# Biased cross-attention followed by a top-two mixture of eight GELU experts

A Trainium2 kernel in raw Bass, and a series of changes to it. Each change is traced through the code, then its result is given.

Raw engine queues run a software pipeline over 16 token tiles: `turn(i)` for `i` from -4 to 17 works on six stages of different tiles, which `stages(i)` names. Each tile goes through layer norm, query projection, scores against 154 keys, softmax, value product, output projection and routing, and its rows are scattered into per-expert lists in `xlist`. Meanwhile 32 weight units stream through four `stage` slots, and each is split into a high half (`w_hi`) and a low half (`w_lo0` to `w_lo3`) inside `wts`, whose bytes hold attention operands until the last units arrive. A second phase then runs 39 list blocks through the expert layers and adds the results to the output. Nothing is ordered automatically: every dependence between engines, PSUM bank sharing included, rests on a counted semaphore.

## The inputs

The reference program's inputs, by name, type and shape:

~~~text
x: float32 [2, 1024, 256]
ctx_1024: float32 [2, 154, 256]
L0_xattn_Wq: float32 [256, 256]
L0_xattn_bq: float32 [256]
L0_xattn_Wkv: float32 [256, 512]
L0_xattn_bkv: float32 [512]
L0_xattn_Wo: float32 [256, 256]
L0_xattn_bo: float32 [256]
L0_ffn_Wg: float32 [256, 8]
L0_ffn_bg: float32 [8]
L0_ffn_W1: float32 [8, 256, 1024]
L0_ffn_b1: float32 [8, 1024]
L0_ffn_W2: float32 [8, 1024, 256]
L0_ffn_b2: float32 [8, 256]
~~~

## The kernel

This version passes the check below. Parts that the changes do not touch are left out, as marked.

~~~python
import math
from contextlib import ExitStack
import numpy as np
import concourse.bass as bass
from concourse import mybir
P = 128
B, NQ, NK, D = 2, 1024, 154, 256
H, DH = 16, 16
E, F = 8, 1024
NT = B * NQ // P
DC = D // P
FC = F // P
NP = H // 2
KW = 160
EXT = 2 * P
LIST = B * NQ + P
NBLK = (2 * B * NQ - E) // P + E
SPARE = NBLK - 2 * B * NQ // P
XROWS = E * LIST + SPARE * P
ROW = 2 * D + 8
UNITS = E * 4
FIRST, LAST = -4, NT + 2
GROUPS = [(0, 3), (3, 3), (6, 2), (8, 3), (11, 3), (14, 2)]
NG = len(GROUPS)
NS = 5
NSTAGE = 4
EPS = 1e-5
KINK = NQ - NK
SX, SW = 2.0**8, 2.0**8
SCALE = 1 / math.sqrt(DH)
SQ, SK = 2.0**6 * SCALE, 2.0**8
S_SCORE = 2.0**14
S_ROW = 2.0**6
S_H = 2.0**6
SLOPES = [2.0 ** (-8.0 * (h + 1) / H) for h in range(H)]
R_BIAS, R_MAX, R_END = 48, 50, 64
C_ID = 0
C_IOTA = C_ID + P
C_BLK = C_IOTA + E
C_HALF = C_BLK + NBLK
C_MINUS = C_HALF + 1
C_MASK = C_MINUS + 1
C_SLOPE = C_MASK + 4
C_LE = C_SLOPE + NK
C_ROW = C_LE + E * E
C_END = C_ROW + 1
H_ID, H_TRI, H_ONE = 0, P, 2 * P
H_BASE, H_SMALL = 3 * P, 3 * P + E
H_END = H_SMALL + P
N_KEYS = 352
K_END = 2 * N_KEYS + NP * 3 * P
A_WK, A_BK, A_BQ = 0, 512, 514
A_CTX, A_END = 770, 770 + DC * B * EXT
A_ONE = A_CTX + DC * EXT
V_W, V_B, V_CTX, V_END = 0, 512, 768, 768 + DC * B * P
O_W, O_WG, O_BG, O_B1, O_BO = 0, 512, 528, 536, 600
O_END = O_BO + D
# ... lines 58 to 102 left out
    def rows(w):
        return w.reshape(DC, P, -1).transpose(1, 0, 2).reshape(P, -1)
    def by_head(w):
        return w.reshape(-1, NP, 2, DH).transpose(0, 2, 3, 1).reshape(w.shape[0], D)
    def spread(v):
        return np.broadcast_to(v.reshape(1, -1), (P, v.size))
# ... lines 109 to 112 left out
    def by_key(keys):
        return keys.reshape(B, -1, DC, P).transpose(3, 0, 2, 1).reshape(P, -1)
# ... lines 115 to 128 left out
def program(nc, x, w1, w2, bias2, pack_a, wq, pack_v, pack_o, b_qk, c32_in, c16_in, kink_in, ids_in, q_rows, k_row, out):
    f32, f16, i32, u32 = mybir.dt.float32, mybir.dt.float16, mybir.dt.int32, mybir.dt.uint32
    ALU = mybir.AluOpType
    ACT = mybir.ActivationFunctionType
    AX = mybir.AxisListType
    ds = bass.ds
    xlist = nc.dram_tensor("xlist", [XROWS, ROW // 2], i32, kind="Internal").ap()
    kd = nc.dram_tensor("kd", [2, R_MAX, NP, B, NK], f16, kind="Internal").ap()
    qd = nc.dram_tensor("qd", [4, 2, R_END, NP, P], f16, kind="Internal").ap()
    md = nc.dram_tensor("md", [2, P, 32], f16, kind="Internal").ap()
    out_rows = out.rearrange("b n d -> (b n) d")
    x_rows = x.rearrange("b n d -> (b n) d")
    with ExitStack() as ctx:
        def sb(name, shape, dt):
            return ctx.enter_context(nc.sbuf_tensor(name, shape, dt))
        def sem(name):
            return ctx.enter_context(nc.semaphore(name))
# ... lines 146 to 167 left out
        def words(n):
            at[0] += n
            assert at[0] <= 11616
            return area[:, at[0] - n:at[0]]
# ... lines 172 to 214 left out
        def region(e, half):
            return wts[:, e, 2 * half:2 * half + 2, :].rearrange("p a k -> p (a k)").bitcast(f32)
# ... lines 217 to 237 left out
        vt = ptt_w[:, 0:3 * H * 17].rearrange("p (s h d) -> p s h d", s=3, h=H)
        ps = ctx.enter_context(nc.psum_tensor("ps", [P, 8, 512], f32))
        o_ps, q_ps, misc = ps[:, 5, :], ps[:, 6, :], ps[:, 7, :]
        h_ps = [[ps[:, 2 * n + m, :] for m in range(2)] for n in range(2)]
        y_ps = [ps[:, 4, :], ps[:, 5, :]]
        xT_ps = [ps[:, 6, :].bitcast(f16)[:, 0:512], ps[:, 7, :].bitcast(f16)[:, 0:512]]
        S = {n: sem(n) for n in """c_in c16_in a_in0 a_in1 wq_in v_in o_in bqk_in kink_in q_init z_kk z_vv z_vt z_pad z_nb z_cum padid list_init
            fold_d wkb_d bks_d k_ps kb_ps k32_d k_hi k_lo kb_d kb_hi kb_lo kd_w0 kd_w1 kk_init kk_in0 kk_in1 v_ps vt_d v_done
            x_in0 x_in1 x_in2 x_in3 x_in4 x_in5 x_in6 x_in7 x2_out
            w_stage0 w_stage1 w_stage2 w_stage3 w_hi w_lo0 w_lo1 w_lo2 w_lo3 bo_up bo_hi bo_lo
            st1_d mv1_d ve1_d rstd1 shift1 xn_d xnT_ps xnT_d q_ps q_hi q_lo qd_w0 qd_w1 qd_w2 qd_w3 q_in0 q_in1 q_in2 q_in3
            s_ps mx_d nb_d nbT_d md_w0 md_w1 m_in0 m_in1 m_in2 m_in3 st_ps p_done pv_d oe_d otr_ps rec_d o_norm oT_ps oT_d pr_ps x2_d
            st2_d mv2_d ve2_d rstd2 shift2 xn2_d xs_hi xs_lo x2T_ps x2T_d lg_ps lg_d m8_d mi_d nm_d e8_d oh_d sel_d
            cum_d rk_ps ohr_d pos_d gates tail_d scat0 scat1
            cnt_ps sched sched_done n_done pads b2_in
            xt_in0 xt_in1 xt_in2 xt_in3 xT_ps_d xT_done h_ps_d h_done hh_hi hh_lo y_ps_d yb_d wa_d wb_d ex_d y_done added apart""".split()}
        s = type("Sems", (), S)
        def wait(eng, semaphore, value):
            if not isinstance(value, int) or value > 0:
                eng.wait_ge(semaphore, value)
        def wait_alone(eng, semaphore, value):
            if not isinstance(value, int):
                eng.wait_ge(semaphore, value).then_inc(s.apart, 1)
            elif value > 0:
                eng.wait_ge(semaphore, value)
        def stages(i):
            return [i + n if 0 <= i + n < NT else None for n in (4, 3, 2, 0, -1, -2)]
        def first_row(t):
            return (t % B) * NQ + (t // B) * P
        def kink_of(t):
            n = t // B - (NQ // P - 2)
            return n if n >= 0 else None
        def weight_units(i):
            if i in (14, 16):
                return [UNITS - 4 + i - 14, UNITS - 3 + i - 14]
            if not -2 <= i < 14:
                return []
            before = [1 if j in (5, 8, 11, 14) else 2 for j in range(i + 2)]
            count = 1 if i + 2 in (5, 8, 11, 14) else 2
            return list(range(sum(before), sum(before) + count))
        def unit_place(u, lo):
            e, second, n = u // 4, u % 4 // 2, u % 2
            if second:
                return wts[:, e, 2:4, :].rearrange("p a k -> p (a k)")[:, n * 2048:(n + 1) * 2048].rearrange(
                    "p (c s d) -> p c s d", c=4, s=2)[:, :, lo, :]
            return wts[:, e, lo, n * 1024:(n + 1) * 1024].rearrange("p (c k) -> p c k", c=4)
        def staged(u):
            return stage[:, u % NSTAGE, :].rearrange("p (c k) -> p c k", c=4)
        def per_block(t, slot):
            return 16 * (t // 4) if isinstance(t, int) else 4 * (t - slot)
        def experts(eng, t, n):
            first = max(t, 0) if isinstance(t, int) else t
            n = min(t + n, NBLK) - first if isinstance(t, int) else n
            _, values = nc.values_load_multi_w_load_instructions(sched_i[0:1, 1, ds(first, n)], engines=[eng.engine],
                                                                 min_val=0, max_val=E - 1,
                                                                 skip_runtime_bounds_check_because="the schedule holds no more than E - 1")
            return [None] * (first - t if isinstance(t, int) else 0) + list(values)
        def blocks(step, eng, first, ahead=None, size=4):
            def group(t, n, slot):
                known = None if ahead is None else experts(eng, t, n + ahead)
                for k in range(n):
                    step(t + k, (slot + k) % 4, *([] if ahead is None else [known[k:]]))
# ... lines 300 to 313 left out
        def _(sp):
            def load_x(t):
                if t >= 8:
                    sp.wait_ge(s.x2_out, 16 * (t - 7))
                    sp.wait_ge(s.xn2_d, t - 7)
                sp.dma_start(xr[:, t % 8, :], x_rows[ds(first_row(t), P), :]).then_inc(S[f"x_in{t % 8}"], 16)
            def store(t):
                sp.wait_ge(s.x2_d, t + 1)
                wait(sp, s.x2_out, 16 * t)
                sp.dma_start(out_rows[ds(first_row(t), P), :], xr[:, t % 8, :]).then_inc(s.x2_out, 16)
            def load_w(u):
                e, second, n, place = u // 4, u % 4 // 2, u % 2, u % NSTAGE
                wait(sp, S[f"w_lo{place}"], u // NSTAGE)
                if second:
                    sp.dma_start(staged(u), w2[e, n * 512:(n + 1) * 512, :].rearrange("(c p) d -> p c d", p=P)).then_inc(S[f"w_stage{place}"], 16)
                else:
                    sp.dma_start(stage[:, place, :], w1[e, n * P:(n + 1) * P, :]).then_inc(S[f"w_stage{place}"], 16)
            def write_q(t):
                k = t % 4
# ... lines 333 to 339 left out
            def q_init_or_read(t):
                if t >= 4:
                    sp.wait_ge(S[f"q_in{t % 4}"], 16 * (t // 4))
            def read_q(t):
                k = t % 4
                sp.wait_ge(S[f"qd_w{k}"], 48 * (t // 4 + 1))
                sp.wait_ge(s.q_init, 16)
                if t >= 4:
                    sp.wait_ge(s.st_ps, NS * (t - 3))
                sp.dma_start(qs[:, k, :, :], qd[k].rearrange("h r n t -> (h r) n t")).then_inc(S[f"q_in{k}"], 16)
            def write_m(t):
                sp.wait_ge(s.nbT_d, t + 1)
                if t >= 2:
                    sp.wait_ge(S[f"m_in{(t - 2) % 4}"], 16 * ((t - 2) // 4 + 1))
                sp.dma_start(md[t % 2], nbT[:, t % 2, :]).then_inc(S[f"md_w{t % 2}"], 16)
            def read_m(t):
                sp.wait_ge(S[f"md_w{t % 2}"], 16 * (t // 2 + 1))
                src = md[t % 2].rearrange("(j h n) t -> h n j t", j=4, h=4)[0:2]
                sp.dma_start(qs[R_MAX:R_MAX + 65:64, t % 4, :, :].rearrange("p n (j t) -> p n j t", j=4), src).then_inc(S[f"m_in{t % 4}"], 16)
# ... lines 359 to 386 left out
            for b in range(B):
                sp.wait_ge(S[f"kd_w{b}"], 80)
                for hh in range(2):
                    cols = slice(hh * KW, hh * KW + NK)
                    sp.dma_start(kk[64 * hh:64 * hh + R_MAX, b, :, cols], kd[hh, :, :, b, :]).then_inc(S[f"kk_in{b}"], 16)
                if b == 0:
                    read_q(0)
# ... lines 394 to 397 left out
            def turn(i):
                f1, f2, sc, mt, b1, b2 = stages(i)
                if 0 <= i + 1 < NT:
                    read_m(i + 1)
                if b2 is not None:
                    store(b2)
                if 4 <= i + 5 < NT:
                    load_x(i + 5)
                if f2 is not None and f2 > 0:
                    write_q(f2)
                    read_q(f2)
                for u in weight_units(i + 1) if i > -3 else []:
                    load_w(u)
                if sc is not None:
                    write_m(sc)
                if i == 2:
                    sp.dma_start(kinks[:], kink_in).then_inc(s.kink_in, 16)
                if 3 <= i < 3 + SPARE:
                    sp.wait_ge(s.padid, 1)
                    n = i - 3
                    sp.dma_start(xlist[E * LIST + n * P:E * LIST + (n + 1) * P, :], pad_rows[:].bitcast(i32)).then_inc(s.list_init, 16)
                if i == NT - 1:
                    sp.wait_ge(s.st_ps, NS * NT)
                    sp.dma_start(b2bc, bias2.rearrange("(o e) d -> o (e d)", o=1).to_broadcast([P, E * D])).then_inc(s.b2_in, 16)
            for i in range(FIRST, LAST):
                turn(i)
            sp.wait_ge(s.list_init, 16 * SPARE)
            pad_lists(sp, range(0, E // 2))
            sp.wait_ge(s.scat0, 16 * NT)
            sp.wait_ge(s.scat1, 16 * NT)
            sp.wait_ge(s.pads, 16 * E)
            sp.wait_ge(s.sched_done, 1)
            def load_block(t, slot):
                _, (r,) = nc.values_load_multi_w_load_instructions(sched_i[0:1, 0, ds(t, 1)], engines=[sp.engine], min_val=0, max_val=XROWS - P,
                                                                   skip_runtime_bounds_check_because="a block of a list or of the spare rows")
                wait_alone(sp, s.xT_ps_d, t - 3)
                wait_alone(sp, s.ex_d, t - 3)
                sp.dma_start(block_rows[slot].bitcast(i32), xlist[ds(r, P), :]).then_inc(S[f"xt_in{slot}"], 16)
# ... lines 436 to 438 left out
        def _(pool):
# ... lines 440 to 446 left out
            def pad_ids():
                pool.wait_ge(s.c16_in, 32)
                pool.wait_ge(s.z_pad, 1)
                pool.tensor_copy(pad_rows[:, 2 * D:2 * D + 2].bitcast(i32), ids[:, NT:NT + 1]).then_inc(s.padid, 1)
            def rstd(t, mv, rs, ready, done, shifted):
                pool.wait_ge(ready, t + 1)
                pool.tensor_tensor(rs[:, 1:2], rs[:, 0:1], c32[:, C_HALF:C_HALF + 1], ALU.pow).then_inc(done, 1)
                pool.wait_ge(done, t + 1)
                pool.tensor_scalar(rs[:, 2:3], mv[:, 0:1], rs[:, 1:2], -1.0, ALU.mult, ALU.mult).then_inc(shifted, 1)
            def chosen(t):
                pool.wait_ge(s.oh_d, t + 1)
# ... lines 458 to 462 left out
            def weights_of(t, q):
                words_ = rows[:, q, 2 * D:ROW]
                z, zsum = e8[:, 1:2], small[:, 1:2]
                pool.tensor_copy(words_[:, 0:2].bitcast(i32), ids[:, t:t + 1]).then_inc(s.tail_d, 1)
                pool.wait_ge(s.e8_d, t + 1)
                pool.tensor_scalar(small[:, 2:3], zsum, 1e-8, 1.0, ALU.mult, ALU.add).then_inc(s.gates, 1)
                pool.wait_ge(s.mi_d, t + 1)
                pool.tensor_copy(words_[:, 2:4].bitcast(f32), mi[:, 0:1]).then_inc(s.tail_d, 1)
                pool.wait_ge(s.gates, 4 * t + 1)
                pool.tensor_tensor(small[:, 3:4], small[:, 2:3], z, ALU.add).then_inc(s.gates, 1)
                pool.wait_ge(s.gates, 4 * t + 2)
                pool.tensor_tensor(small[:, 4:5], small[:, 3:4], c32[:, C_MINUS:C_MINUS + 1], ALU.pow).then_inc(s.gates, 1)
                pool.wait_ge(s.gates, 4 * t + 3)
                pool.tensor_tensor(words_[:, 6:8].bitcast(f32), small[:, 4:5], z, ALU.mult).then_inc(s.gates, 1)
                pool.wait_ge(s.gates, 4 * t + 4)
                pool.tensor_tensor(words_[:, 4:6].bitcast(f32), small[:, 4:5], words_[:, 6:8].bitcast(f32), ALU.subtract).then_inc(s.tail_d, 1)
            def rows_lo(t, q):
                pool.wait_ge(s.xs_hi, t + 1)
                pool.tensor_tensor(rows[:, q, D:2 * D], xn2[:], rows[:, q, 0:D], ALU.subtract).then_inc(s.xs_lo, 1)
            def dispatch(t, q):
                pool.wait_ge(s.xs_lo, t + 1)
                pool.wait_ge(s.tail_d, 3 * (t + 1))
                pool.wait_ge(s.pos_d, t + 1)
                for c in range(2):
                    pool.indirect_dma_start(
                        out=xlist, out_offset=bass.IndirectOffsetOnAxis(ap=pos[:, q, c:c + 1], axis=0),
                        in_=rows[:, q, :].bitcast(i32), in_offset=None).then_inc(S[f"scat{q}"], 16)
            def turn(i):
                f1, f2, sc, mt, b1, b2 = stages(i)
                if b2 is not None and b2 > 0:
                    dispatch(b2 - 1, (b2 - 1) % 2)
                if b2 is not None:
                    rows_lo(b2, b2 % 2)
                    chosen(b2)
                if f1 is not None:
                    rstd(f1, mv1, rs1, s.ve1_d, s.rstd1, s.shift1)
                if b2 is not None:
                    weights_of(b2, b2 % 2)
                if b1 is not None:
                    rstd(b1, mv2, rs2, s.ve2_d, s.rstd2, s.shift2)
                if i == -2:
                    pad_ids()
            for i in range(FIRST, LAST):
                turn(i)
            dispatch(NT - 1, (NT - 1) % 2)
            pool.wait_ge(s.x2_out, 16 * NT)
            def add_block(t, slot):
                wait_alone(pool, s.y_done, t + 1)
# ... lines 511 to 518 left out
        def _(act):
            def split_w_hi(u):
                act.wait_ge(S[f"w_stage{u % NSTAGE}"], 16 * (u // NSTAGE + 1))
                if u == UNITS - 4:
                    act.wait_ge(s.q_lo, NT)
                    for t in (NT - 2, NT - 1):
                        act.wait_ge(S[f"qd_w{t % 4}"], 48 * (t // 4 + 1))
                if u == UNITS - 2:
                    act.wait_ge(s.pv_d, 4 * NT)
                if u == 4 * (E - 2):
                    act.wait_ge(s.v_done, 10)
                nc.scalar.activation(unit_place(u, 0), staged(u), ACT.Copy, scale=SW).then_inc(s.w_hi, 1)
            def exps(t, k):
                act.wait_ge(s.st_ps, NS * t + k + 1)
                wait(act, s.pv_d, 4 * (t - 1) + k)
                dst = ptt[:, t % 2, :] if k == 0 else ptu[:, k - 1, :]
                nc.scalar.activation(dst, ps[:, 3 + (NS * t + k) % 2, :], ACT.Exp, scale=1.0 / S_SCORE).then_inc(s.p_done, 1)
            def values():
                act.wait_ge(s.z_vv, 1)
                for n in range(3 * B):
                    r, b = n // B, n % B
                    act.wait_ge(s.vt_d, n + 1)
                    even, odd = (vt[:, n % 3].rearrange("p (n h) d -> p n h d", h=2)[:, :, hh, :] for hh in range(2))
                    to = vv[:, b].rearrange("p (n h) k d -> p n h k d", h=2)
                    m = [c32[:, C_MASK + j:C_MASK + j + 1] for j in range(4)]
                    if r == 0:
                        nc.scalar.copy(to[:, :, 0, 0, 0:17], even).then_inc(s.v_done, 1)
                    elif r == 1:
                        nc.scalar.activation(to[:, :, 0, 1, 0:17], even, ACT.Copy, scale=m[0]).then_inc(s.v_done, 1)
                        nc.scalar.activation(to[:, :, 1, 0, 0:17], odd, ACT.Copy, scale=m[1]).then_inc(s.v_done, 1)
                    else:
                        for par in range(2):
                            nc.scalar.activation(to[:, par::2, 1, 1, 0:17], odd[:, par::2], ACT.Copy, scale=m[2 + par]).then_inc(s.v_done, 1)
            def turn(i):
                f1, f2, sc, mt, b1, b2 = stages(i)
                units = weight_units(i)
                if b2 is not None:
                    normed2(b2)
                if f2 is not None and f2 > 0:
                    turned(f2)
                if b1 is not None:
                    act.wait_ge(s.pv_d, 4 * b1 + 4)
                    wait(act, s.otr_ps, b1)
                    nc.scalar.copy(o_sb[:], o_ps).then_inc(s.oe_d, 1)
                if f2 is not None and f2 > 0:
                    query(f2)
                if i < -1 and f1 is not None and f1 > 0:
                    normed1(f1)
                if b2 is not None:
                    act.wait_ge(s.x2T_ps, b2 + 1)
                    wait(act, s.lg_ps, b2)
                    nc.scalar.copy(x2T[:], misc[:, 0:D]).then_inc(s.x2T_d, 1)
                    wait(act, S[f"scat{b2 % 2}"], 32 * (b2 // 2))
                    nc.scalar.copy(rows[:, b2 % 2, 0:D], xn2[:]).then_inc(s.xs_hi, 1)
                if mt is not None:
                    exps(mt, 0)
                    exps(mt, 1)
                if b1 is not None:
                    act.wait_ge(s.oT_ps, b1 + 1)
                    wait(act, s.pr_ps, b1)
                    nc.scalar.copy(oT[:], misc[:, 0:D]).then_inc(s.oT_d, 1)
                if mt is not None:
                    exps(mt, 2)
                if b2 is not None:
                    act.wait_ge(s.nm_d, b2 + 1)
                    wait(act, s.tail_d, 3 * b2)
                    nc.scalar.activation(e8[:], m8[:], ACT.Exp, bias=small[:, 0:1], accum_out=small[:, 1:2]).then_inc(s.e8_d, 1)
                if i == -3:
                    values()
                for u in units[0:1]:
                    split_w_hi(u)
                if mt is not None:
                    exps(mt, 3)
                    exps(mt, 4)
                if i >= -1 and f1 is not None:
                    normed1(f1)
                for u in units[1:2]:
                    split_w_hi(u)
            def normed1(t):
                act.wait_ge(s.shift1, t + 1)
                wait(act, s.xnT_ps, t)
                nc.scalar.activation(xn, xr[:, t % 8, :], ACT.Identity, bias=rs1[:, 2:3], scale=rs1[:, 1:2]).then_inc(s.xn_d, 1)
            def normed2(t):
                act.wait_ge(s.shift2, t + 1)
                wait(act, s.x2T_ps, t)
                wait(act, s.xs_lo, t)
                nc.scalar.activation(xn2[:], xr[:, t % 8, :], ACT.Identity, bias=rs2[:, 2:3], scale=rs2[:, 1:2]).then_inc(s.xn2_d, 1)
                act.wait_ge(s.xn2_d, t + 1)
            def turned(t):
                act.wait_ge(s.xnT_ps, t + 1)
                wait(act, s.q_ps, t)
                nc.scalar.copy(xnT, q_ps[:, 0:D]).then_inc(s.xnT_d, 1)
            def query(t):
                act.wait_ge(s.q_ps, t + 1)
                if t >= 2:
                    act.wait_ge(S[f"qd_w{(t - 2) % 4}"], 48 * ((t - 2) // 4 + 1))
                nc.scalar.activation(q16[:, t % 2, 0, :], q_ps[:, D:2 * D], ACT.Copy, scale=SQ).then_inc(s.q_hi, 1)
            normed1(0)
            turned(0)
            for b in range(B):
                act.wait_ge(s.k32_d, 2 * (b + 1))
                nc.scalar.copy(k16[:, b, 0], k32[:, b]).then_inc(s.k_hi, 1)
                act.wait_ge(s.kb_d, b + 1)
                nc.scalar.copy(kb16[:, b, 0], kb32[:, b]).then_inc(s.kb_hi, 1)
                if b == 0:
                    query(0)
                act.wait_ge(s.kb_lo, b + 1)
                for hh in range(2):
                    act.dma_start(kd[hh, R_BIAS:R_MAX, :, b].rearrange("a n k -> n a k"), kb16[hh * NP:(hh + 1) * NP, b]).then_inc(S[f"kd_w{b}"], 16)
            for i in range(FIRST, LAST):
                turn(i)
# ... lines 630 to 633 left out
            def copy_rows(t, par):
                act.wait_ge(s.xT_ps_d, t + 1)
                wait(act, s.h_ps_d, 2 * (t - 1))
                nc.scalar.copy(xT[par], xT_ps[par]).then_inc(s.xT_done, 1)
# ... lines 638 to 646 left out
            def step(t, slot, e):
                if not isinstance(t, int) or t + 2 < NBLK:
                    copy_rows(t + 2, slot % 2)
                if not isinstance(t, int) or 0 <= t + 1 < NBLK:
                    gelu_block(t + 1, e[1], 1 - slot % 2)
            blocks(step, act, -2, 1)
        @block.vector
        def _(dve):
            def norm1(t):
                dve.wait_ge(S[f"x_in{t % 8}"], 16 * (t // 8 + 1))
                dve.bn_stats(st1[:], xr[:, t % 8, :]).then_inc(s.st1_d, 1)
                dve.wait_ge(s.st1_d, t + 1)
                wait(dve, s.xn_d, t)
                dve.bn_aggr(mv1[:], st1[:]).then_inc(s.mv1_d, 1)
                dve.wait_ge(s.mv1_d, t + 1)
                dve.tensor_scalar(rs1[:, 0:1], mv1[:, 1:2], EPS, 1.0, ALU.add, ALU.mult).then_inc(s.ve1_d, 1)
            def query_lo(t):
                dve.wait_ge(s.q_hi, t + 1)
                dve.scalar_tensor_tensor(out=q16[:, t % 2, 1, :], in0=q_ps[:, D:2 * D], scalar=SQ, in1=q16[:, t % 2, 0, :],
                                         op0=ALU.mult, op1=ALU.subtract).then_inc(s.q_lo, 1)
            dve.memset(kk_w.bitcast(u32), 0).then_inc(s.z_kk, 1)
            norm1(0)
            dve.wait_ge(s.a_in0, 16)
            dve.tensor_scalar(bk_s, a_sb[:, A_BK:A_BK + 2], SK, None, ALU.mult).then_inc(s.bks_d, 1)
            dve.tensor_tensor(prod.rearrange("p (c n) -> p c n", c=DC), wk_sb,
                              a_sb[:, A_BQ:A_BQ + D].unsqueeze(1).to_broadcast([P, DC, D]), ALU.mult).then_inc(s.wkb_d, 1)
            dve.wait_ge(s.wkb_d, 1)
            dve.tensor_reduce(wkb.rearrange("p c (h n) -> p (c h) n", h=2), prod.rearrange("p (g d n) -> p g n d", g=4, d=DH),
                              AX.X, ALU.add).then_inc(s.wkb_d, 1)
            dve.wait_ge(s.bqk_in, 16)
            dve.tensor_tensor(fold[:, 0:DH], bk16[:, 0:DH], bk16[:, DH:2 * DH], ALU.mult).then_inc(s.fold_d, 1)
            dve.wait_ge(s.fold_d, 1)
            dve.tensor_reduce(fold[:, DH:DH + 1], fold[:, 0:DH], AX.X, ALU.add).then_inc(s.fold_d, 1)
            dve.wait_ge(s.fold_d, 2)
            dve.tensor_scalar(fold[:, DH + 1:DH + 2], fold[:, DH:DH + 1], S_ROW * SCALE, None, ALU.mult).then_inc(s.fold_d, 1)
            dve.wait_ge(s.fold_d, 3)
            dve.wait_ge(s.c_in, 16)
            dve.tensor_scalar(slope, c32[0:H, C_SLOPE:C_SLOPE + NK], fold[:, DH + 1:DH + 2], None, ALU.add).then_inc(s.fold_d, 1)
            dve.wait_ge(s.bks_d, 1)
            for b in range(B):
                cols = slice(b * NK, (b + 1) * NK)
                for hh in range(2):
                    dve.wait_ge(s.k_ps, 2 * b + hh + 1)
                    dve.tensor_scalar(k32[:, b, hh], ps[:, hh, cols], SK, bk_s[:, hh:hh + 1], ALU.mult, ALU.add).then_inc(s.k32_d, 1)
                dve.wait_ge(s.fold_d, 4)
                dve.wait_ge(s.kb_ps, b + 1)
                dve.scalar_tensor_tensor(out=kb32[:, b], in0=ps[0:H, 2, cols], scalar=S_ROW * SCALE, in1=slope,
                                         op0=ALU.mult, op1=ALU.add).then_inc(s.kb_d, 1)
                dve.wait_ge(s.k_hi, b + 1)
                dve.tensor_tensor(k16[:, b, 1], k32[:, b], k16[:, b, 0], ALU.subtract).then_inc(s.k_lo, 1)
                dve.wait_ge(s.kb_hi, b + 1)
                dve.tensor_tensor(kb16[:, b, 1], kb32[:, b], kb16[:, b, 0], ALU.subtract).then_inc(s.kb_lo, 1)
                if b == 0:
                    query_lo(0)
            def bo_split():
                dve.wait_ge(s.o_in, 16)
                dve.tensor_scalar(bo_row, bo_row, 2.0**7, None, ALU.mult).then_inc(s.bo_up, 1)
                dve.wait_ge(s.bo_up, 1)
                dve.tensor_copy(bo16, bo_row).then_inc(s.bo_hi, 1)
                dve.wait_ge(s.bo_hi, 1)
                dve.scalar_tensor_tensor(out=bo_hl[:], in0=bo16, scalar=c32[0:2, C_ROW:C_ROW + 1], in1=bo_row,
                                         op0=ALU.mult, op1=ALU.add).then_inc(s.bo_lo, 1)
            def split_w_lo(u):
                dve.wait_ge(s.w_hi, u + 1)
                dve.scalar_tensor_tensor(out=unit_place(u, 1), in0=staged(u), scalar=SW, in1=unit_place(u, 0),
                                         op0=ALU.mult, op1=ALU.subtract).then_inc(S[f"w_lo{u % NSTAGE}"], 1)
            def values():
                dve.wait_ge(s.v_in, 16)
                dve.wait_ge(s.z_vt, 1)
                for n in range(3 * B):
                    r, b = n // B, n % B
                    dve.wait_ge(s.v_ps, B * (r + 1))
                    wait(dve, s.v_done, {3: 1, 4: 2, 5: 4}.get(n, 0))
                    dve.tensor_tensor(vt[:, n % 3, :, 0:DH], ps[:, 3 + r, b * D:(b + 1) * D].rearrange("p (h d) -> p h d", h=H),
                                      v_sb[:, V_B:V_B + D].rearrange("p (h d) -> p h d", h=H), ALU.add).then_inc(s.vt_d, 1)
            def maxima(t, g):
                first, n = GROUPS[g]
                dve.wait_ge(s.s_ps, NG * t + g + 1)
                dve.tensor_reduce(mx[:, first:first + n], ps[:, (NG * t + g) % 3, 0:n * KW].rearrange("p (h k) -> p h k", h=n)[:, :, 0:NK],
                                  AX.X, ALU.max).then_inc(s.mx_d, 1)
            def turn(i):
                f1, f2, sc, mt, b1, b2 = stages(i)
                units, earlier = weight_units(i), weight_units(i - 1)
                if b2 is not None and b2 > 0:
                    positions(b2 - 1)
                if i < 0 and f1 is not None and f1 > 0:
                    norm1(f1)
                if sc is not None and i >= 0:
                    for g in range(3):
                        maxima(sc, g)
                if f2 is not None and f2 > 0:
                    query_lo(f2)
# ... lines 739 to 741 left out
                if b1 is not None:
# ... lines 743 to 747 left out
                    dve.tensor_tensor(o32[:].rearrange("p (h d) -> p h d", h=H), ov[:, :, 0:DH],
                                      rec[:].unsqueeze(2).to_broadcast([P, H, DH]), ALU.mult).then_inc(s.o_norm, 1)
                if b2 is not None:
                    dve.wait_ge(s.lg_ps, b2 + 1)
# ... lines 752 to 756 left out
                    dve.wait_ge(s.m8_d, b2 + 1)
                    dve.tensor_scalar(small[:, 0:1], m8[:, 0:1], -1.0, None, ALU.mult).then_inc(s.nm_d, 1)
                    wait(dve, s.tail_d, 3 * b2)
                    dve.max_index(mi[:], m8[:], lg[:]).then_inc(s.mi_d, 1)
                    dve.wait_ge(s.mi_d, b2 + 1)
                    wait(dve, s.sel_d, b2)
                    wait(dve, s.ohr_d, b2)
                    dve.tensor_tensor(oh[:], c32[:, C_IOTA:C_IOTA + E].unsqueeze(1).to_broadcast([P, 2, E]),
                                      mi[:, 0:2].unsqueeze(2).to_broadcast([P, 2, E]), ALU.is_equal).then_inc(s.oh_d, 1)
                if sc is not None:
                    maxima(sc, 3)
                if i >= 0 and f1 is not None:
                    norm1(f1)
                for u in earlier[1:2] if i < NT else []:
                    split_w_lo(u)
                if sc is not None:
                    maxima(sc, 4)
                for u in units[0:1] if i < NT else []:
                    split_w_lo(u)
                if b1 is not None:
                    dve.wait_ge(s.pr_ps, b1 + 1)
                    dve.tensor_tensor(xr[:, b1 % 8, :], misc[:, D:2 * D], xr[:, b1 % 8, :], ALU.add).then_inc(s.x2_d, 1)
                    dve.wait_ge(s.x2_d, b1 + 1)
                    dve.bn_stats(st2[:], xr[:, b1 % 8, :]).then_inc(s.st2_d, 1)
                if sc is not None:
                    maxima(sc, 5)
                if b1 is not None:
                    dve.wait_ge(s.st2_d, b1 + 1)
                    wait(dve, s.xn2_d, b1)
                    dve.bn_aggr(mv2[:], st2[:]).then_inc(s.mv2_d, 1)
                if sc is not None:
                    if sc == 0:
                        dve.wait_ge(s.z_nb, 1)
                    dve.wait_ge(s.mx_d, NG * (sc + 1))
                    dve.tensor_scalar(nb16[:, 0:H].rearrange("q (h n) -> q h n", h=2), mx[:].rearrange("q (n h) -> q h n", h=2), -1.0 / S_SCORE, None,
                                      ALU.mult).then_inc(s.nb_d, 1)
                if b1 is not None:
                    dve.wait_ge(s.mv2_d, b1 + 1)
                    dve.tensor_scalar(rs2[:, 0:1], mv2[:, 1:2], EPS, 1.0 / (SX * SX), ALU.add, ALU.mult).then_inc(s.ve2_d, 1)
                if sc is not None:
                    dve.wait_ge(s.nb_d, sc + 1)
                    wait(dve, S[f"md_w{sc % 2}"], 16 * (sc // 2))
                    dve.transpose(nbT[:, sc % 2, :], nb16[:]).then_inc(s.nbT_d, 1)
                for u in earlier[1:2] + units[0:1] if i >= NT else []:
                    split_w_lo(u)
                if i == -3:
                    values()
                if i == -1:
                    bo_split()
            def positions(t):
                dve.wait_ge(s.rk_ps, t + 1)
                dve.wait_ge(s.oh_d, t + 1)
                dve.tensor_tensor(ohr[:], oh[:], misc[:, 264:264 + E].unsqueeze(1).to_broadcast([P, 2, E]), ALU.mult).then_inc(s.ohr_d, 1)
                dve.wait_ge(s.ohr_d, t + 1)
                wait(dve, S[f"scat{t % 2}"], 32 * (t // 2))
                with nc.allow_low_precision(reason="whole numbers below 2^24"):
                    dve.tensor_reduce(pos[:, t % 2, :], ohr[:], AX.X, ALU.add).then_inc(s.pos_d, 1)
# ... lines 814 to 817 left out
            def then(ins):
                n_sched[0] += 1
                ins.then_inc(s.sched, 1)
                dve.wait_ge(s.sched, n_sched[0])
# ... lines 822 to 840 left out
            dve.scalar_tensor_tensor(out=sched_i[0:1, 0, 0:NBLK], in0=blk[0:1, :], scalar=float(P), in1=gained[0:1, :],
                                     op0=ALU.mult, op1=ALU.add).then_inc(s.sched_done, 1)
            then(dve.tensor_reduce(expert, ended, AX.X, ALU.add))
            then(dve.tensor_scalar(expert, expert, float(E - 1), None, ALU.min))
# ... lines 845 to 847 left out
            def split_h(t, m, par):
                cols = slice(m * 512, (m + 1) * 512)
                dve.wait_ge(s.h_done, 2 * t + m + 1)
                wait(dve, s.y_ps_d, t - 1)
                dve.tensor_scalar(hh_[par][:, 0, cols], h32[par][:, cols], S_H, None, ALU.mult).then_inc(s.hh_hi, 1)
                dve.wait_ge(s.hh_hi, 2 * t + m + 1)
                dve.scalar_tensor_tensor(out=hh_[par][:, 1, cols], in0=h32[par][:, cols], scalar=S_H, in1=hh_[par][:, 0, cols],
                                         op0=ALU.mult, op1=ALU.subtract).then_inc(s.hh_lo, 1)
            def extract(t, slot):
                dve.wait_ge(S[f"xt_in{slot}"], per_block(t, slot) + 16)
                wait(dve, s.y_done, t - 3)
                dve.scalar_tensor_tensor(out=wsel[:, slot, 0:1], in0=pay[slot][:, 1:2], scalar=sched_f[:, 1, ds(t, 1)],
                                         in1=pay[slot][:, 2:3], op0=ALU.is_equal, op1=ALU.mult).then_inc(s.wa_d, 1)
                wait(dve, s.added, 16 * (t - 3))
                dve.tensor_copy(row_id[:, slot:slot + 1], pay[slot][:, 0:1].bitcast(i32)).then_inc(s.wb_d, 1)
                dve.wait_ge(s.wa_d, t + 1)
                dve.tensor_tensor(wsel[:, slot, 1:2], wsel[:, slot, 0:1], pay[slot][:, 3:4], ALU.add).then_inc(s.ex_d, 1)
            def weigh(t, e, slot):
# ... lines 866 to 868 left out
                dve.scalar_tensor_tensor(out=ysb[par][:], in0=y_ps[par][:, 0:D], scalar=1.0 / (S_H * SW), in1=b2bc[:, ds(e * D, D)],
                                         op0=ALU.mult, op1=ALU.add).then_inc(s.yb_d, 1)
                dve.wait_ge(s.yb_d, 2 * t + 1)
                dve.scalar_tensor_tensor(out=ysb[par][:], in0=y_ps[par][:, D:2 * D], scalar=1.0 / (S_H * SW), in1=ysb[par][:],
                                         op0=ALU.mult, op1=ALU.add).then_inc(s.yb_d, 1)
                dve.wait_ge(s.yb_d, 2 * t + 2)
                dve.wait_ge(s.ex_d, t + 1)
                dve.tensor_scalar(ysb[par][:], ysb[par][:], wsel[:, slot, 1:2], None, ALU.mult).then_inc(s.y_done, 1)
            def step(t, slot, e):
                ahead = not isinstance(t, int) or 0 <= t + 1 < NBLK
# ... lines 879 to 888 left out
        def _(pe):
            def mm(out_, lhsT, rhs, start, stop, skip=False):
                return nc.tensor.matmul(out_, lhsT, rhs, start=start, stop=stop, skip_group_check=skip)
            THREE = ((0, 0), (0, 1), (1, 0))
            def turn_normed(t):
                pe.wait_ge(s.xn_d, t + 1)
                wait(pe, s.q_lo, t)
                for c in range(DC):
                    last = nc.tensor.transpose(q_ps[:, c * P:(c + 1) * P], xn[:, c * P:(c + 1) * P], ident)
                last.then_inc(s.xnT_ps, 1)
            def query(t):
                pe.wait_ge(s.xnT_d, t + 1)
                for hh in range(2):
                    for c in range(DC):
                        last = mm(q_ps[:, D + hh * P:D + (hh + 1) * P], wq_sb[:, c, hh * P:(hh + 1) * P], xnT[:, c * P:(c + 1) * P],
                                  c == 0, c == 1)
                last.then_inc(s.q_ps, 1)
            def keys_of(b):
                pe.wait_ge(S[f"a_in{b}"], 16)
                cols = slice(b * NK, (b + 1) * NK)
                for hh in range(2):
                    if b == 1:
                        pe.wait_ge(s.k32_d, hh + 1)
                    for c in range(DC):
                        last = mm(ps[:, hh, cols], wk_sb[:, c, hh * P:(hh + 1) * P], ctxT[:, b, c, 0:NK], c == 0, c == 1)
                    last.then_inc(s.k_ps, 1)
                if b == 0:
                    pe.wait_ge(s.wkb_d, 2)
                else:
                    pe.wait_ge(s.kb_d, 1)
                for c in range(DC):
                    last = mm(ps[0:H, 2, cols], wkb[:, c, :], ctxT[:, b, c, 0:NK], c == 0, c == 1)
                last.then_inc(s.kb_ps, 1)
            keys_of(0)
            pe.wait_ge(s.c_in, 16)
            turn_normed(0)
            pe.wait_ge(s.wq_in, 16)
            query(0)
            keys_of(1)
            def values():
                pe.wait_ge(s.v_in, 16)
                for r in range(3):
                    for b in range(B):
                        for c in range(DC):
                            keys = ctxL[:, b, c, :] if r == 2 else ctxT[:, b, c, r * P:(r + 1) * P]
                            last = mm(ps[:, 3 + r, b * D:(b + 1) * D], keys, wv_sb[:, c, :], c == 0, c == 1)
                        last.then_inc(s.v_ps, 1)
            def diagonal(p, n):
                at_ = 2 * N_KEYS + (3 * p + n) * P
                return kinks[:, at_:at_ + P]
            def scores(t, g):
                b, slot, kink = t % B, t % 4, kink_of(t)
                seq = NG * t + g
                if t == 0 and g == 0:
                    pe.wait_ge(s.kk_init, 32)
                    pe.wait_ge(s.kk_in0, 32)
                    pe.wait_ge(s.kb_d, 2)
                if t == 1 and g == 0:
                    pe.wait_ge(s.kk_in1, 32)
# ... lines 948 to 1009 left out
            def turn(i):
# ... lines 1011 to 1020 left out
                if b2 is not None:
                    pe.wait_ge(s.xn2_d, b2 + 1)
                    wait(pe, s.ohr_d, b2)
                    for c in range(DC):
                        last = nc.tensor.transpose(misc[:, c * P:(c + 1) * P], xn2[:, c * P:(c + 1) * P], ident)
                    last.then_inc(s.x2T_ps, 1)
                if b1 is not None:
                    pe.wait_ge(s.oe_d, b1 + 1)
# ... lines 1029 to 1056 left out
                if b1 is not None:
                    pe.wait_ge(s.oT_d, b1 + 1)
                    if b1 == 0:
                        pe.wait_ge(s.o_in, 16)
                        pe.wait_ge(s.bo_lo, 1)
                        pe.wait_ge(s.c16_in, 32)
                    for c in range(DC):
# ... lines 1064 to 1092 left out
            def turn_rows(t, slot):
                pe.wait_ge(S[f"xt_in{slot}"], per_block(t, slot) + 16)
                wait(pe, s.xT_done, t - 1)
                for n in range(4):
                    last = nc.tensor.transpose(xT_ps[slot % 2][:, n * P:(n + 1) * P], xt[slot][:, n * P:(n + 1) * P], ident16)
                last.then_inc(s.xT_ps_d, 1)
# ... lines 1099 to 1136 left out
_NAMES = ["x", "w1", "w2", "b2", "pack_a", "wq", "pack_v", "pack_o", "b_qk"]
def kernel(**inputs):
# ... lines 1139 to 1143 left out
    for name, a in [(n, given[n]) for n in _NAMES] + list(constants().items()):
        arrays[f"in_{name}"] = a
        args.append(nc.dram_tensor(f"in_{name}", a.shape, mybir.dt.from_np(a.dtype), kind="ExternalInput").ap())
    args.append(nc.dram_tensor("out_0", (B, NQ, D), mybir.dt.float32, kind="ExternalOutput").ap())
# ... lines 1148 to 1151 left out
~~~

## The check

Each version is built for the chip and then run in the instruction-level simulator with its race detector on. The run must end, and the outputs must be finite and agree with the reference within bounds. A version can fail by a data race (a PSUM bank conflict among them), a semaphore race, a deadlock, NaN or inf, wrong values, a read of memory that it has not written, or a refusal by the build. The simulator fills memory that was never written with NaN and refuses most reads of bytes that still belong to an earlier tile.

## Change 1, to the kernel above

~~~diff
--- before.py
+++ after.py
@@ -767,11 +767,11 @@
                     maxima(sc, 3)
                 if i >= 0 and f1 is not None:
                     norm1(f1)
-                for u in earlier[1:2] if i < NT else []:
+                for u in earlier[1:2]:
                     split_w_lo(u)
                 if sc is not None:
                     maxima(sc, 4)
-                for u in units[0:1] if i < NT else []:
+                for u in units[0:1]:
                     split_w_lo(u)
                 if b1 is not None:
                     dve.wait_ge(s.pr_ps, b1 + 1)
@@ -797,8 +797,6 @@
                     dve.wait_ge(s.nb_d, sc + 1)
                     wait(dve, S[f"md_w{sc % 2}"], 16 * (sc // 2))
                     dve.transpose(nbT[:, sc % 2, :], nb16[:]).then_inc(s.nbT_d, 1)
-                for u in earlier[1:2] + units[0:1] if i >= NT else []:
-                    split_w_lo(u)
                 if i == -3:
                     values()
                 if i == -1:
@@ -907,8 +905,6 @@
                 pe.wait_ge(S[f"a_in{b}"], 16)
                 cols = slice(b * NK, (b + 1) * NK)
                 for hh in range(2):
-                    if b == 1:
-                        pe.wait_ge(s.k32_d, hh + 1)
                     for c in range(DC):
                         last = mm(ps[:, hh, cols], wk_sb[:, c, hh * P:(hh + 1) * P], ctxT[:, b, c, 0:NK], c == 0, c == 1)
                     last.then_inc(s.k_ps, 1)
~~~

The change gives `split_w_lo` one position per unit in the Vector `turn` for all `i`, and drops the `k32_d` waits of `keys_of(1)`. Two things are to be checked: whether the `keys_of(1)` matmuls into `ps[:, hh, cols]` start only after the Vector reads of those banks for batch 0, and whether `w_hi` for the last units arrives without Vector work that now follows `split_w_lo`.

In `keys_of(b)` the output `ps[:, hh, cols]` lies in bank `hh` on all 128 partitions: batch 0 fills columns 0 to 153, batch 1 columns 154 to 307. Vector reads the batch 0 columns in the `k32[:, b, hh]` instruction, which raises `k32_d`. PE runs `keys_of(0)`, `turn_normed(0)`, `query(0)`, `keys_of(1)`. From Vector it has waited only for `wkb_d` 2 and, through `xn_d` 1, for the earlier `norm1(0)`. After the `wkb_d` reduce Vector still runs four `fold_d` instructions before it reads bank 0. `a_in1` is a load, and `kb_d` 1 is asked after both `hh` groups.

So PE may write bank 0 while Vector reads it. Disjoint columns do not help: the Trainium skill ("PSUM — Partial Sum Buffer") counts any two engines on one bank and quadrant as a collision. This is a data race at the first `hh` group.

The other place holds. Only units 30 and 31 move, and ACT's turn 16 asks `shift2` 15 and `nm_d` 15, both resting on Vector work that stands before `split_w_lo(30)`.

Verdict: it fails with a data race.

Result: the version failed with a data race.

~~~text
PsumBankConflict: PSUM bank conflict (core 0): PE WRITE(ps) and the earlier DVE READ(ps) both use PSUM bank 0, partitions 0-31, and nothing orders them: the earlier instruction is DVE instruction #12 and engine PE is only synchronized with DVE instructions through #7. Two engines may not access one 2048-byte PSUM bank within the same 32-partition quadrant at the same time, reads included and whether or not their bytes overlap (here partitions 0-127 on DVE and 0-127 on PE): the bank is one single-ported RAM per partition and the hardware does not arbitrate. On trn2 the NEFF runs to completion and NRT reports TRAINIUM_NC_ERROR_TYPE_PSUM_COLLISION (NRT_EXEC_COMPLETED_WITH_ERR, code 1004), a colliding read can return corrupted data and a colliding Activation or DVE write is mostly dropped; measured for every pairing of a PE write, an Activation read or write and a DVE read or write in one block, clean across quadrants and across banks. Order the two with a semaphore wait, or put them on different banks. (neuron-cc's scheduler fences such pairs, in a pass concourse does not run; Tile serializes the accesses to each PSUM bank.)
[cut]
~~~

## Change 2, to the kernel above

~~~diff
--- before.py
+++ after.py
@@ -767,11 +767,11 @@
                     maxima(sc, 3)
                 if i >= 0 and f1 is not None:
                     norm1(f1)
-                for u in earlier[1:2] if i < NT else []:
+                for u in earlier[1:2]:
                     split_w_lo(u)
                 if sc is not None:
                     maxima(sc, 4)
-                for u in units[0:1] if i < NT else []:
+                for u in units[0:1]:
                     split_w_lo(u)
                 if b1 is not None:
                     dve.wait_ge(s.pr_ps, b1 + 1)
@@ -797,8 +797,6 @@
                     dve.wait_ge(s.nb_d, sc + 1)
                     wait(dve, S[f"md_w{sc % 2}"], 16 * (sc // 2))
                     dve.transpose(nbT[:, sc % 2, :], nb16[:]).then_inc(s.nbT_d, 1)
-                for u in earlier[1:2] + units[0:1] if i >= NT else []:
-                    split_w_lo(u)
                 if i == -3:
                     values()
                 if i == -1:
@@ -914,8 +912,6 @@
                     last.then_inc(s.k_ps, 1)
                 if b == 0:
                     pe.wait_ge(s.wkb_d, 2)
-                else:
-                    pe.wait_ge(s.kb_d, 1)
                 for c in range(DC):
                     last = mm(ps[0:H, 2, cols], wkb[:, c, :], ctxT[:, b, c, 0:NK], c == 0, c == 1)
                 last.then_inc(s.kb_ps, 1)
~~~

The change gives `split_w_lo` one position per unit in the Vector `turn` for all `i`, and drops the `kb_d` wait of `keys_of(1)`. Two things are to be checked: whether the last units' `w_hi` arrives without Vector work that now follows `split_w_lo`, and whether the second matmul group into `ps[0:H, 2, cols]` starts only after the Vector read that makes `kb32[:, 0]`.

`NT` is 16, so only turns 16 and 17 change, and `weight_units(16)` is [30, 31]. Vector now reaches `split_w_lo(30)` before the `x2_d`, `st2_d`, `mv2_d` and `ve2_d` work of tile 15. Before raising `w_hi` 31, ACT's turn 16 asks `shift2` 15, `oT_ps` 16, `pr_ps` 15, `nm_d` 15, `pv_d` 64 and `w_stage2` 128. Tile 15's `ve2_d` feeds `shift2` 16, which `normed2(15)` asks in turn 17. That place holds.

In `keys_of(1)` the last waits left are `k32_d` 1 and 2, ahead of the two `hh` groups. On Vector, `k32_d` 2 is raised by the second `k32` instruction. The next instruction waits `fold_d` 4 and `kb_ps` 1, reads `ps[0:H, 2, cols]` for `kb32[:, 0]` and raises `kb_d` 1, which PE no longer asks.

PE therefore writes columns 154 to 307 of bank 2, partitions 0 to 15, while Vector may be reading columns 0 to 153 there. Bank and quadrant are the same, which the Trainium skill ("PSUM — Partial Sum Buffer") forbids whatever the columns. The two accesses race.

Verdict: it fails with a data race.

Result: the version failed with a data race.

~~~text
PsumBankConflict: PSUM bank conflict (core 0): PE WRITE(ps) and the earlier DVE READ(ps) both use PSUM bank 2, partitions 0-31, and nothing orders them: the earlier instruction is DVE instruction #14 and engine PE is only synchronized with DVE instructions through #13. Two engines may not access one 2048-byte PSUM bank within the same 32-partition quadrant at the same time, reads included and whether or not their bytes overlap (here partitions 0-15 on DVE and 0-15 on PE): the bank is one single-ported RAM per partition and the hardware does not arbitrate. On trn2 the NEFF runs to completion and NRT reports TRAINIUM_NC_ERROR_TYPE_PSUM_COLLISION (NRT_EXEC_COMPLETED_WITH_ERR, code 1004), a colliding read can return corrupted data and a colliding Activation or DVE write is mostly dropped; measured for every pairing of a PE write, an Activation read or write and a DVE read or write in one block, clean across quadrants and across banks. Order the two with a semaphore wait, or put them on different banks. (neuron-cc's scheduler fences such pairs, in a pass concourse does not run; Tile serializes the accesses to each PSUM bank.)
[cut]
~~~

## Change 3, to the kernel above

~~~diff
--- before.py
+++ after.py
@@ -244,7 +244,7 @@
         S = {n: sem(n) for n in """c_in c16_in a_in0 a_in1 wq_in v_in o_in bqk_in kink_in q_init z_kk z_vv z_vt z_pad z_nb z_cum padid list_init
             fold_d wkb_d bks_d k_ps kb_ps k32_d k_hi k_lo kb_d kb_hi kb_lo kd_w0 kd_w1 kk_init kk_in0 kk_in1 v_ps vt_d v_done
             x_in0 x_in1 x_in2 x_in3 x_in4 x_in5 x_in6 x_in7 x2_out
-            w_stage0 w_stage1 w_stage2 w_stage3 w_hi w_lo0 w_lo1 w_lo2 w_lo3 bo_up bo_hi bo_lo
+            w_stage0 w_stage1 w_stage2 w_stage3 w_hi w_sc w_lo0 w_lo1 w_lo2 w_lo3 bo_up bo_hi bo_lo
             st1_d mv1_d ve1_d rstd1 shift1 xn_d xnT_ps xnT_d q_ps q_hi q_lo qd_w0 qd_w1 qd_w2 qd_w3 q_in0 q_in1 q_in2 q_in3
             s_ps mx_d nb_d nbT_d md_w0 md_w1 m_in0 m_in1 m_in2 m_in3 st_ps p_done pv_d oe_d otr_ps rec_d o_norm oT_ps oT_d pr_ps x2_d
             st2_d mv2_d ve2_d rstd2 shift2 xn2_d xs_hi xs_lo x2T_ps x2T_d lg_ps lg_d m8_d mi_d nm_d e8_d oh_d sel_d
@@ -275,6 +275,7 @@
             before = [1 if j in (5, 8, 11, 14) else 2 for j in range(i + 2)]
             count = 1 if i + 2 in (5, 8, 11, 14) else 2
             return list(range(sum(before), sum(before) + count))
+        seconds = [weight_units(i)[1] for i in range(FIRST, LAST) if len(weight_units(i)) > 1]
         def unit_place(u, lo):
             e, second, n = u // 4, u % 4 // 2, u % 2
             if second:
@@ -476,6 +477,9 @@
                 pool.tensor_tensor(words_[:, 6:8].bitcast(f32), small[:, 4:5], z, ALU.mult).then_inc(s.gates, 1)
                 pool.wait_ge(s.gates, 4 * t + 4)
                 pool.tensor_tensor(words_[:, 4:6].bitcast(f32), small[:, 4:5], words_[:, 6:8].bitcast(f32), ALU.subtract).then_inc(s.tail_d, 1)
+            def split_w_lo(u):
+                pool.wait_ge(s.w_sc, seconds.index(u) + 1)
+                pool.tensor_tensor(unit_place(u, 1), staged(u), unit_place(u, 0), ALU.subtract).then_inc(S[f"w_lo{u % NSTAGE}"], 1)
             def rows_lo(t, q):
                 pool.wait_ge(s.xs_hi, t + 1)
                 pool.tensor_tensor(rows[:, q, D:2 * D], xn2[:], rows[:, q, 0:D], ALU.subtract).then_inc(s.xs_lo, 1)
@@ -498,6 +502,8 @@
                     rstd(f1, mv1, rs1, s.ve1_d, s.rstd1, s.shift1)
                 if b2 is not None:
                     weights_of(b2, b2 % 2)
+                for u in weight_units(i - 1)[1:2]:
+                    split_w_lo(u)
                 if b1 is not None:
                     rstd(b1, mv2, rs2, s.ve2_d, s.rstd2, s.shift2)
                 if i == -2:
@@ -528,6 +534,9 @@
                 if u == 4 * (E - 2):
                     act.wait_ge(s.v_done, 10)
                 nc.scalar.activation(unit_place(u, 0), staged(u), ACT.Copy, scale=SW).then_inc(s.w_hi, 1)
+                if u in seconds:
+                    act.wait_ge(s.w_hi, u + 1)
+                    nc.scalar.activation(stage[:, u % NSTAGE, :], stage[:, u % NSTAGE, :], ACT.Copy, scale=SW).then_inc(s.w_sc, 1)
             def exps(t, k):
                 act.wait_ge(s.st_ps, NS * t + k + 1)
                 wait(act, s.pv_d, 4 * (t - 1) + k)
@@ -726,7 +735,7 @@
                                   AX.X, ALU.max).then_inc(s.mx_d, 1)
             def turn(i):
                 f1, f2, sc, mt, b1, b2 = stages(i)
-                units, earlier = weight_units(i), weight_units(i - 1)
+                units = weight_units(i)
                 if b2 is not None and b2 > 0:
                     positions(b2 - 1)
                 if i < 0 and f1 is not None and f1 > 0:
@@ -767,8 +776,6 @@
                     maxima(sc, 3)
                 if i >= 0 and f1 is not None:
                     norm1(f1)
-                for u in earlier[1:2] if i < NT else []:
-                    split_w_lo(u)
                 if sc is not None:
                     maxima(sc, 4)
                 for u in units[0:1] if i < NT else []:
@@ -797,7 +804,7 @@
                     dve.wait_ge(s.nb_d, sc + 1)
                     wait(dve, S[f"md_w{sc % 2}"], 16 * (sc // 2))
                     dve.transpose(nbT[:, sc % 2, :], nb16[:]).then_inc(s.nbT_d, 1)
-                for u in earlier[1:2] + units[0:1] if i >= NT else []:
+                for u in units[0:1] if i >= NT else []:
                     split_w_lo(u)
                 if i == -3:
                     values()
~~~

The change moves `split_w_lo` for each turn's second unit from Vector to Pool, with ACT scaling `stage` in place and signalling `w_sc`. Two things are to be checked: whether Pool's write of `unit_place(u, 1)` is ordered after every earlier use of those bytes, Vector's included, and whether `load_w`, `w_sc` and the two engines' `w_lo` increments keep each `stage` slot in order without a cyclic wait.

ACT writes `unit_place(u, 0)`, and for a unit in `seconds` it then waits `w_hi` u + 1 and raises `w_sc`. Pool waits for that count, so whatever ACT has waited for also precedes Pool's write. Before unit 24 ACT has passed `k32_d` 4, `kb_lo` 2, `vt_d` 6 and `v_done` 10; from unit 28 also `q_lo` 16 and the `qd_w` stores; from unit 30 also `pv_d` 64. Vector's own splits touch other units' bytes, because `unit_place` separates them by `e`, half and `n`. Pool's write is ordered.

In a second unit's slot the high copy has ended before the in-place scaling, Vector no longer reads the slot, and `load_w(u + 4)` waits for Pool's `w_lo`. No unit is split before its load, so both engines' increments of one `w_lo` come in unit order, eight per slot.

Pool's split in turn i needs ACT's turn i - 1, which asks `shift1` from Pool's `rstd` of turn i - 1, already issued. A turn holds at most two units, so `load_w` for turn k needs units of turn k - 2 or earlier. No circle closes.

Verdict: it passes the check.

Result: the version passed the check.

## Change 4, to the kernel above

~~~diff
--- before.py
+++ after.py
@@ -767,11 +767,11 @@
                     maxima(sc, 3)
                 if i >= 0 and f1 is not None:
                     norm1(f1)
-                for u in earlier[1:2] if i < NT else []:
+                for u in earlier[1:2]:
                     split_w_lo(u)
                 if sc is not None:
                     maxima(sc, 4)
-                for u in units[0:1] if i < NT else []:
+                for u in units[0:1]:
                     split_w_lo(u)
                 if b1 is not None:
                     dve.wait_ge(s.pr_ps, b1 + 1)
@@ -797,8 +797,6 @@
                     dve.wait_ge(s.nb_d, sc + 1)
                     wait(dve, S[f"md_w{sc % 2}"], 16 * (sc // 2))
                     dve.transpose(nbT[:, sc % 2, :], nb16[:]).then_inc(s.nbT_d, 1)
-                for u in earlier[1:2] + units[0:1] if i >= NT else []:
-                    split_w_lo(u)
                 if i == -3:
                     values()
                 if i == -1:
~~~

The change drops the separate late position of `split_w_lo` for `i >= NT`, so the Vector `turn` runs it beside `maxima` for every `i`. Two things are to be checked: whether ACT can reach `w_hi` for the last units without the `x2_d` or `ve2_d` work that now follows on Vector, and whether the bytes of `unit_place(u, 1)` have no remaining reader at the earlier point.

With `NT` 16 only turns 16 and 17 change. In turn 16 `units` is [30, 31] and `earlier` is empty, so `split_w_lo(30)` now precedes tile 15's `x2_d` to `ve2_d` work. ACT's turn 16 asks `shift2` 15, `nm_d` 15, `oT_ps` 16, `pr_ps` 15, `tail_d` 42, `pv_d` 64 and `w_stage2` 128 before `w_hi` 31. Vector raised `ve2_d` 15 in turn 15, and `o_norm` 16 and `nm_d` 15 earlier in turn 16. SP loads units 30 and 31 in its turn 15, behind `store(13)`, which asks `x2_d` 14. Tile 15's `ve2_d` is needed for `shift2` 16, asked in ACT's turn 17. Unit 31 waits `w_hi` 32, which ACT raises at the end of turn 16. No circle forms.

Both low halves lie in `wts[:, 7, 2:4, :]`. `split_w_lo` waits `w_hi` u + 1, and ACT raises `w_hi` 31 only after `pv_d` 64, four counts for each of 16 tiles, having passed `q_lo` 16 and the last `qd_w` stores at unit 28. That chain, not the position in Vector's turn, orders the write after the attention readers, so it still holds at the earlier point.

Verdict: it passes the check.

Result: the version passed the check.
